# Audio tower: patch embedding, attention, and top-two mixture of experts

A Trainium2 kernel in raw Bass, and a series of changes to it. Each change is traced through the code, then its result is given.

The kernel embeds patches of 128 sequences into 124 tokens each, applies layer norms and attention, then sends every token to two of six experts. Part one is a software pipeline of 36 steps over 32 groups of four sequences. In step `it` each engine handles group `it - s` at stage `s`, and eight PSUM banks are shared between stages. Pool scatters finished records into per-expert rows in DRAM. Part two runs 67 tiles of 512 rows through the expert layers and adds the results into `out`. Order between engines comes from hand-placed semaphores; `bank_read` waits on the first listed use whose group lies in range, then returns.

## The inputs

The reference program's inputs, by name, type and shape:

~~~text
x: float32 [128, 1000, 16]
L0_tok_W: float32 [256, 256]
L0_tok_b: float32 [256]
L0_tok_gamma: float32 [256]
L0_tok_beta: float32 [256]
L0_attn_Wq: float32 [256, 256]
L0_attn_bq: float32 [256]
L0_attn_Wk: float32 [256, 256]
L0_attn_bk: float32 [256]
L0_attn_Wv: float32 [256, 256]
L0_attn_bv: float32 [256]
L0_attn_scale: float32 [1]
L0_ffn_router_w1: float32 [256, 128]
L0_ffn_router_b1: float32 [128]
L0_ffn_router_w2: float32 [128, 6]
L0_ffn_router_b2: float32 [6]
L0_ffn_expert_w1: float32 [6, 256, 256]
L0_ffn_expert_b1: float32 [6, 256]
L0_ffn_expert_w2: float32 [6, 256, 256]
L0_ffn_expert_b2: float32 [6, 256]
L0_ffn_expert_w3: float32 [6, 256, 256]
L0_ffn_expert_b3: float32 [6, 256]
~~~

## The kernel

This version passes the check below. Parts that the changes do not touch are left out, as marked.

~~~python
from contextlib import ExitStack
import numpy as np
import concourse.bass as bass
from concourse import mybir
F32 = mybir.dt.float32
F32R = mybir.dt.float32r
BF16 = mybir.dt.bfloat16
I32 = mybir.dt.int32
U32 = mybir.dt.uint32
ALU = mybir.AluOpType
ACT = mybir.ActivationFunctionType
AX_X = mybir.AxisListType.X
P = 128
BATCH, SEQ, FEAT = 128, 1000, 16
PATCH, STRIDE = 16, 8
TOK = (SEQ - PATCH) // STRIDE + 1
ROWS_X = SEQ * FEAT // P
D = 256
DC = D // P
NE, TOPK = 6, 2
E8 = 8
EPS = 1e-5
GB = 4
G = BATCH // GB
GT = GB * TOK
NTOK = BATCH * TOK
DEPTH = 5
RING = 3
SENT = 4
KEPT = 4
TILE = 512
TB = TILE // P
REGION = NTOK + TILE
NT = (NTOK * TOPK + NE * (TILE - 1)) // TILE
REC = D + E8 + 1
SLOTS = 4
WSLOTS = 2
AHEAD = 2
NCHUNK = NE * 3 * DC
assert NCHUNK == G + DEPTH - 1
SMALL = 2 * DC + D + E8
LN1_N, AV_N, TOPK_N, POS_N = 25, 14, 25, 4
ADDED = 16 * TB
SPARE = NT - NTOK * TOPK // TILE
LAST = 3
LAST_SLOT = (G - LAST) % SENT
FIRST_SENT = 16 * GB * TOPK * len(range(LAST_SLOT, G - LAST, SENT))
ALL_SENT = FIRST_SENT + 16 * GB * TOPK * LAST
ROWS_AT, NEEDS_AT, EXPERTS_AT, ADDS_AT = 12, 17, 19, 20
def wait(eng, sem, value):
    if value <= 0:
        return
    eng.wait_ge(sem, value)
def wait_apart(eng, sem, value, passed):
    eng.wait_ge(sem, value)
    eng.sem_inc(passed, 1)
def audio_tower(nc, x, tok_w, tok_b, tok_gamma, tok_beta, wq, bq, wk, bk, wv, bv, scale,
                rw1, rb1, rw2, rb2, eweights, esmall, out):
    with ExitStack() as ctx:
        def sb(name, shape, dt=F32):
            return ctx.enter_context(nc.sbuf_tensor(name, shape, dt))
        def sem(name):
            return ctx.enter_context(nc.semaphore(name))
        banks = [ctx.enter_context(nc.psum_tensor(f"bank{i}", [P, 512], F32)) for i in range(8)]
        rows_dram = nc.dram_tensor("expert_rows", [NE * REGION + SPARE * TILE, REC], F32, kind="Internal").ap()
        split_dram = nc.dram_tensor("split_weights", [NCHUNK, P, 2 * D], F32, kind="Internal").ap()
# ... lines 67 to 125 left out
        with ExitStack() as part_a:
            def sba(name, shape, dt=F32):
                return part_a.enter_context(nc.sbuf_tensor(name, shape, dt))
# ... lines 129 to 154 left out
        S = {n: sem(n) for n in (
# ... lines 156 to 171 left out
        N_TOK = 16 * 3
        N_CONST = 16 * 13
        def uses(slot, ring):
            return (G - slot + ring - 1) // ring
        def pipeline(step):
            def straight(it):
                def group_of(s):
                    g = it - s
                    return (g, g % RING, g // RING) if 0 <= g < G else None
                step(it, group_of)
            for it in range(G + DEPTH - 1):
                straight(it)
        def write_pads(eng, experts):
            eng.wait_ge(S["table"], 1)
            for e in experts:
                at = eng.value_load(pad_at[0:1, e:e + 1], min_val=0, max_val=NE * REGION)
                eng.dma_start(rows_dram[bass.ds(at, TILE), :].rearrange("(p j) n -> p (j n)", p=P),
                              pad_rows[:].rearrange("p j n -> p (j n)")).then_inc(S["pads_written"], 16)
        def slot_of(it, group_of):
            return it % RING, it // RING
        def bank_read(eng, *uses):
            for s, g, count in uses:
                if 0 <= g < G:
                    eng.wait_ge(s, count)
                    return
        def fetched(slot, rnd):
            return (rnd * (SLOTS // WSLOTS) + slot // WSLOTS + 1) * 16
        def landed(t, slot, rnd):
            return (rnd * (SLOTS // 2) + slot // 2 + 1) * ADDED if t >= 0 else 0
        def tiles(step):
            for t in range(NT + 1):
                step(t, t % SLOTS, t // SLOTS)
        block = ctx.enter_context(nc.Block())
        @block.sync
        def _(sp):
            def const(dst, src):
                sp.dma_start(dst, src).then_inc(S["const_loaded"], 16)
            def load_x(g, slot):
                wait(sp, S["xT_low"], g - RING + 1)
                sp.dma_start(x_in[:, slot, :], x[:, bass.ds(g * (GB * ROWS_X), GB * ROWS_X)]
                             ).then_inc(x_loaded[slot], 16)
            def load_chunk(n, slot, rnd):
                wait(sp, S["w_low"], n - RING + 1)
                sp.dma_start(raw_w[:, slot, :], eweights[bass.ds(n, 1), :, :].rearrange("o p n -> (o p) n")
                             ).then_inc(raw_loaded[slot], 16)
            load_x(0, 0)
            sp.dma_start(proj_raw["tok"][:], tok_w.rearrange("(c p) n -> p c n", p=P)).then_inc(S["tok_loaded"], 16)
            for r in (0, 32):
                sp.dma_start(bias_raw["tok"][r:r + 1, :], tok_b).then_inc(S["tok_loaded"], 16)
            const(wq_raw[:], wq.rearrange("(c p) n -> p c n", p=P))
            const(bias_raw["v"][0:1, :], bv)
            const(rw1_sb[:], rw1.rearrange("(c p) n -> p c n", p=P))
            const(rw2_sb[:], rw2)
            const(rb2_bc[:], rb2.to_broadcast([P, NE]))
            const(rb1_col[:], rb1)
            load_chunk(0, 0, 0)
            def spare_rows(i):
                if i < 2:
                    sp.dma_start(out[NTOK + i * TILE:NTOK + (i + 1) * TILE, :].rearrange("(p j) n -> p j n", p=P),
                                 pad_rows[:, :, 0:D]).then_inc(S["dummy_cleared"], 16)
                else:
                    at = NE * REGION + (i - 2) * TILE
                    src = pad_rows[:] if i % 2 == 0 else xg[:, 0, :, :]
                    sp.dma_start(rows_dram[at:at + TILE, :].rearrange("(p j) n -> p (j n)", p=P),
                                 src.rearrange("p j n -> p (j n)")).then_inc(S["dummy_cleared"], 16)
            sp.wait_ge(S["pool_const"], 18)
            def step(it, group_of):
                slot_it, rnd_it = slot_of(it, group_of)
                if it + 1 < G:
                    load_x(it + 1, (slot_it + 1) % RING)
                if it + 1 < NCHUNK:
                    load_chunk(it + 1, (slot_it + 1) % RING, rnd_it)
                if it == 1:
                    sp.wait_ge(S["bv_ready"], 1)
                    for j in range(GB):
                        sp.dma_start(v_sb[TOK:TOK + 1, j, :], bv_row[:]).then_inc(S["bv_placed"], 16)
                sp.wait_ge(S["w_low"], it + 1)
                sp.wait_ge(S["w_high"], it + 1)
                sp.dma_start(split_dram[bass.ds(it, 1), :, :].rearrange("o p n -> (o p) n"),
                             half_w[:, slot_it, :, :].rearrange("p b n -> p (b n)").bitcast(F32)
                             ).then_inc(w_stored[slot_it], 16)
                if G - 1 <= it < G - 1 + AHEAD:
                    slot = it - (G - 1)
                    for i in range(RING):
                        sp.wait_ge(w_stored[i], 16 * (3 * DC // RING))
                    sp.dma_start(w_sb[slot][:].rearrange("p a c b n -> p (a c) (b n)").bitcast(F32),
                                 split_dram[0:3 * DC, :, :].rearrange("q p n -> p q n")).then_inc(S["first_loaded"], 16)
                    sp.dma_start(small[:, slot, :], esmall[0, :, :]).then_inc(S["first_loaded"], 16)
                if group_of(2):
                    g, slot, rnd = group_of(2)
                    sp.wait_ge(S["av"], g * AV_N + 1 + GB)
                    sp.dma_start(out[bass.ds(g * GT, GT), :].rearrange("(b p) n -> p b n", p=TOK),
                                 h[0:TOK, g % KEPT, :, :]).then_inc(h2_stored[g % KEPT], 16)
                if DEPTH <= it < DEPTH + 2 + SPARE:
                    spare_rows(it - DEPTH)
            pipeline(step)
            def expert_of(t):
                return sp.value_load(exp_tab[0:1, bass.ds(t, 1)], min_val=0, max_val=NE - 1)
            def load_layers(t, layers):
                expert = expert_of(t)
                fresh = sp.value_load(wload_tab[0:1, bass.ds(t, 1)], min_val=0, max_val=1)
                for n in layers:
                    sp.dma_start(w_sb[t % WSLOTS][:, n, :, :, :].rearrange("p c b n -> p c (b n)").bitcast(F32),
                                 split_dram[bass.ds(expert * (3 * DC) + n * DC, DC), :, :].rearrange("q p n -> p q n"),
                                 cond=fresh != 0).then_inc(w_loaded[t % WSLOTS][n], 16)
            def load_small(t):
                expert = expert_of(t)
                fresh = sp.value_load(load_tab[0:1, bass.ds(t, 1)], min_val=0, max_val=1)
                sp.dma_start(small[:, t % SLOTS, :], esmall[bass.ds(expert, 1), :, :].rearrange("o p n -> (o p) n"),
                             cond=fresh != 0).then_inc(small_loaded[t % SLOTS], 16)
            def row_of(t):
                return sp.value_load(row_tab[0:1, bass.ds(t, 1)], min_val=0, max_val=NE * REGION + (SPARE - 1) * TILE)
            def load_rows(slot, row):
                sp.dma_start(xg[:, slot, :, :].rearrange("p j n -> p (j n)"),
                             rows_dram[bass.ds(row, TILE), :].rearrange("(p j) n -> p (j n)", p=P)
                             ).then_inc(rows_loaded[slot], 16)
            def first_tile_rows(t):
                row = row_of(t)
                sp.wait_ge(S["table"], NEEDS_AT)
                need = sp.value_load(need_tab[0:1, t:t + 1], min_val=FIRST_SENT, max_val=ALL_SENT)
                wait_apart(sp, scattered[LAST_SLOT], need, S["sp_passed"])
                load_rows(t, row)
            for i in range(SENT):
                sp.wait_ge(scattered[i], 16 * GB * TOPK * len(range(i, G - LAST, SENT)))
            sp.wait_ge(S["dummy_cleared"], 16 * (2 + SPARE))
            sp.wait_ge(S["table"], ROWS_AT)
            first_tile_rows(0)
            first_tile_rows(1)
            sp.wait_ge(S["table"], EXPERTS_AT)
            sp.wait_ge(S["first_loaded"], 32 * AHEAD)
            for i in range(RING):
                sp.wait_ge(w_stored[i], 16 * (NCHUNK // RING))
            load_small(0)
            load_layers(0, range(3))
# ... lines 306 to 312 left out
            def next_rows(t):
                if t < NT:
                    wait_apart(sp, S["txT_ps"], (t - SLOTS + 1) * 2, S["sp_passed"])
                    wait_apart(sp, S["tail_kept"], (t - SLOTS + 1) * 2, S["sp_passed"])
                    load_rows(t % SLOTS, row_of(t))
# ... lines 318 to 335 left out
        def _(pool):
# ... lines 337 to 368 left out
            def inverse_std(which, ready, g):
                pool.tensor_scalar(vareps[0:TOK, which, :], mv[0:TOK, which, :, 1], EPS, None,
                                   ALU.add).then_inc(ready, 1)
                pool.wait_ge(ready, g * 2 + 1)
                pool.tensor_tensor(rstd[0:TOK, which, :], vareps[0:TOK, which, :], neghalf[0:TOK, :],
                                   ALU.pow).then_inc(ready, 1)
            def scatter(g, pieces):
                slot = g % SENT
                sent = scattered[slot if g < G - LAST else LAST_SLOT]
                for n in pieces:
                    if g == G - 1 and n == GB * TOPK - 1:
                        pool.wait_ge(S["pads_written"], 16 * NE)
                    j, k = divmod(n, TOPK)
                    pool.indirect_dma_start(
                        rows_dram, bass.IndirectOffsetOnAxis(ap=row_i[0:TOK, slot, j, k:k + 1], axis=0),
                        rec[0:TOK, slot, j, :], None).then_inc(sent, 16)
            def step(it, group_of):
                x0, x2, x4, x5 = (group_of(s) for s in (0, 2, 4, 5))
                if x0:
                    g, slot, rnd = x0
                    wait_apart(pool, S["ln1"], g * LN1_N + 2 * GB, S["pool_passed"])
                    inverse_std(0, S["rstd1"], g)
                if x5:
                    scatter(x5[0], range(4, 6))
                if x0:
                    g, slot, rnd = x0
                    wait(pool, S["xn1_ready"], g * GB)
                    wait_apart(pool, S["ln1"], g * LN1_N + 6 * GB, S["pool_passed"])
                    inverse_std(1, S["rstd2"], g)
                if x5:
                    scatter(x5[0], range(6, 8))
                if x2:
                    g, slot, rnd = x2
                    wait(pool, S["xn2_ready"], g * GB)
                    wait_apart(pool, S["av"], g * AV_N + 1 + 3 * GB, S["pool_passed"])
                    inverse_std(2, S["rstd3"], g)
                if x4:
                    g, slot, rnd = x4
                    pool.wait_ge(S["pos"], (g + 1) * POS_N)
                    pool.wait_ge(S["topk"], (g + 1) * TOPK_N)
                    wait_apart(pool, S["xn2_ready"], (g + 1) * GB, S["pool_passed"])
                    scatter(g, range(4 if g < G - 1 else GB * TOPK))
            pipeline(step)
            for i in range(KEPT):
                pool.wait_ge(h2_stored[i], 16 * uses(i, KEPT))
            pool.wait_ge(S["dummy_cleared"], 16 * (2 + SPARE))
            pool.wait_ge(S["table"], ADDS_AT)
            def add_tile(t, slot, rnd):
                if t == 0:
                    return
                s = (slot - 1) % SLOTS
                ys = (slot - 1) % 2
                if t in (2, 3):
                    pool.wait_ge(y_added[1 - ys], ADDED)
                elif t > 3:
                    at = pool.value_load(add_tab[0:1, bass.ds(t - 1, 1)], min_val=ADDED, max_val=NT * ADDED)
                    pool.wait_ge(y_added[1 - ys], at)
                wait_apart(pool, S["y_gated"], t * TB, S["pool_passed"])
                for j in range(TB):
                    pool.indirect_dma_start(
                        out, bass.IndirectOffsetOnAxis(ap=tail[:, s, j, E8:].bitcast(I32), axis=0),
                        yo[:, ys, j, :], None, compute_op=ALU.add).then_inc(y_added[ys], 16)
            tiles(add_tile)
        @block.tensor
        def _(pe):
            pe.wait_ge(S["pool_const"], 20)
            def product(bank, lhs, rhs, first, last):
                for n, (a, b) in enumerate(((0, 0), (0, 1), (1, 0))):
                    mm = pe.matmul(bank, lhs[a], rhs[b], start=(first and n == 0), stop=(last and n == 2))
                return mm
# ... lines 439 to 465 left out
            def step(it, group_of):
                x0, x1, x2, x3, x4 = (group_of(s) for s in range(DEPTH))
                if x1:
                    g, slot, rnd = x1
                    for c in range(DC):
                        bank_read(pe, (S["av"], it - 3, (it - 3) * AV_N + 3 + 2 * c), (S["q_sb"], it - 2, (it - 2) * 2 + 2))
                        for j in range(GB):
                            pe.wait_ge(S["xn1_ready"], g * GB + j + 1)
                            mm = pe.transpose(banks[1 + c][:, j * TOK:(j + 1) * TOK],
                                              xn1[0:TOK, j, c * P:(c + 1) * P], ident[0:TOK, 0:TOK])
                        mm.then_inc(S["xn1T_ps"], 1)
                if x2:
                    g, slot, rnd = x2
                    pe.wait_ge(S["q_sb"], g * 2 + 2)
                    bank_read(pe, (S["rh_sb"], it - 4, it - 3), (S["probs_ready"], it - 3, (it - 3) * GB + GB))
                    for j in range(GB):
                        for c in range(DC):
                            mm = pe.matmul(banks[5][0:TOK, j * TOK:(j + 1) * TOK], qT[:, c, j * TOK:(j + 1) * TOK],
                                           xn1T[:, g % 2, c, j * TOK:(j + 1) * TOK], start=(c == 0), stop=(c == DC - 1))
                    mm.then_inc(S["scores_ps"], 1)
                if x0:
                    g, slot, rnd = x0
                    pe.wait_ge(S["xT_high"], g + 1)
                    pe.wait_ge(S["xT_low"], g + 1)
                    if it == 0:
                        pe.wait_ge(S["proj_low"], 2)
                    for pair in range(2):
                        bank_read(pe, (S["v_ready"], it - 2, (it - 2) * 2 + pair + 1),
                                  (S["ln1"], it - 1, (it - 1) * LN1_N + 2 * GB + 2 + 2 * pair))
                        for j in (0, 1):
                            at = (2 * pair + j) * ROWS_X
                            into = banks[6 + pair][0:TOK, j * D:(j + 1) * D]
                            for c in range(DC):
                                product(into, [t[:, at + c:at + c + TOK] for t in (xT_hi, xT_lo)],
                                        [proj["tok"][:, b, c, :] for b in range(2)], c == 0, False)
                            mm = pe.matmul(into, ones_r[:, 0:TOK], bias_row["tok"][:], start=False, stop=True)
                        mm.then_inc(S["tok_ps"], 1)
                if it == 0:
                    fold()
                if x3:
                    g, slot, rnd = x3
                    for c in range(DC):
                        if c == 0:
                            bank_read(pe, (S["pos"], it - 5, (it - 5) * POS_N + 1), (S["xn2T_sb"], it - 4, (it - 4) * 2 + 1))
                        else:
                            bank_read(pe, (S["pT_sb"], it - 3, it - 2), (S["xn2T_sb"], it - 4, (it - 4) * 2 + 2))
                        for j in range(GB):
                            pe.wait_ge(S["xn2_ready"], g * GB + j + 1)
                            mm = pe.transpose(banks[3 + c][:, j * TOK:(j + 1) * TOK],
                                              rec[0:TOK, g % SENT, j, c * P:(c + 1) * P], ident[0:TOK, 0:TOK])
                        mm.then_inc(S["xn2T_ps"], 1)
                if it == 1:
                    pe.wait_ge(S["proj_low"], 4)
                if x1:
                    g, slot, rnd = x1
                    pe.wait_ge(S["xn1T_sb"], g * 4 + 4)
                    pe.wait_ge(S["xn1T_low"], g * 2 + 2)
                    bank_read(pe, (S["topk"], it - 4, (it - 4) * TOPK_N + 1), (S["q_sb"], it - 2, (it - 2) * 2 + 1))
                    for m in range(DC):
                        for c in range(DC):
                            mm = product(banks[m][:, 0:GT], [proj["q"][:, b, c, m * P:(m + 1) * P] for b in range(2)],
                                         [xn1T_hi[:, c, :], xn1T_lo[:, c, :]], c == 0, c == DC - 1)
                        mm.then_inc(S["q_ps"], 1)
                if x4:
                    g, slot, rnd = x4
                    pe.wait_ge(S["topk"], g * TOPK_N + 18)
                    bank_read(pe, (S["xn2T_sb"], it - 3, (it - 3) * 2 + 1), (S["pos"], it - 5, (it - 5) * POS_N + 1))
                    W = GB * E8
                    pe.matmul(banks[3][0:TOK, 0:W], before[0:TOK, 0:TOK], picked[0:TOK, :], start=True, stop=False,
                              skip_group_check=True)
                    for k in range(1, GB):
                        pe.matmul(banks[3][0:TOK, k * E8:W], ones[0:TOK, 0:TOK], picked[0:TOK, 0:W - k * E8],
                                  start=False, stop=False, skip_group_check=True)
                    for k in range(GB):
                        mm = pe.matmul(banks[3][0:TOK, W:W + E8], ones[0:TOK, 0:TOK], picked[0:TOK, k * E8:(k + 1) * E8],
                                       start=False, stop=(k == GB - 1), skip_group_check=True)
                    mm.then_inc(S["pos_ps"], 1)
                if x2:
                    g, slot, rnd = x2
                    bank_read(pe, (S["xn2T_sb"], it - 3, (it - 3) * 2 + 2), (S["pT_sb"], it - 3, it - 2))
                    for j in range(GB):
                        pe.wait_ge(S["probs_ready"], g * GB + j + 1)
                        mm = pe.transpose(banks[4][0:TOK + 1, j * TOK:(j + 1) * TOK], probs[0:TOK, j, :],
                                          ident[0:TOK, 0:TOK])
                    mm.then_inc(S["pT_ps"], 1)
                if x3:
                    g, slot, rnd = x3
                    pe.wait_ge(S["xn2T_sb"], g * 2 + 2)
                    bank_read(pe, (S["probs_ready"], it - 2, (it - 2) * GB + GB), (S["rh_sb"], it - 4, it - 3))
                    for c in range(DC):
                        mm = pe.matmul(banks[5][:, 0:GT], rw1_sb[:, c, :], xn2T[:, c, :],
                                       start=(c == 0), stop=(c == DC - 1))
                    mm.then_inc(S["rh_ps"], 1)
                if x2:
                    g, slot, rnd = x2
                    pe.wait_ge(S["pT_sb"], g + 1)
                    pe.wait_ge(S["v_ready"], g * 2 + 2)
                    if it == 2:
                        pe.wait_ge(S["bv_placed"], 16 * GB)
                    for pair in range(2):
                        bank_read(pe, ((S["q_sb"], it - 1, (it - 1) * 2 + 2), (S["xn1T_sb"], it - 1, (it - 1) * 4 + 2))[pair],
                                  (S["av"], it - 3, (it - 3) * AV_N + 3 + 2 * pair))
                        for j in (0, 1):
# ... lines 569 to 572 left out
                if x3:
                    g, slot, rnd = x3
                    pe.wait_ge(S["rh_sb"], g + 1)
                    bank_read(pe, (S["q_sb"], it - 1, (it - 1) * 2 + 1), (S["topk"], it - 4, (it - 4) * TOPK_N + 1))
                    for j in range(GB):
                        mm = pe.matmul(banks[0][0:TOK, j * E8:j * E8 + NE], rhT[:, j * TOK:(j + 1) * TOK], rw2_sb[:],
                                       start=True, stop=True)
                    mm.then_inc(S["logits_ps"], 1)
                if x1:
                    g, slot, rnd = x1
                    for pair in range(2):
                        bank_read(pe, (S["ln1"], it, it * LN1_N + 2 * GB + 2 + 2 * pair),
                                  (S["v_ready"], it - 2, (it - 2) * 2 + pair + 1))
                        for j in (0, 1):
# ... lines 587 to 593 left out
            def turn(t, slot, rnd):
                pe.wait_ge(rows_loaded[slot], rnd * 16 + 16)
                for c in range(DC):
                    wait(pe, S["tx_act"], t * 4 - 3 + c)
                    for j in range(TB):
                        mm = pe.transpose(banks[c][:, j * P:(j + 1) * P], xg[:, slot, j, c * P:(c + 1) * P], ident[:])
                    mm.then_inc(S["txT_ps"], 1)
            def layer(slot, n, bank, hi, lo, read, count, done):
                w = w_sb[slot % WSLOTS]
                for m in range(DC):
                    wait(pe, read, count + m)
                    for c in range(DC):
                        for p, (wh, act) in enumerate(((0, hi), (0, lo), (1, hi))):
                            mm = pe.matmul(banks[bank + m][:], w[:, n, c, wh, m * P:(m + 1) * P], act[:, c, :],
                                           start=(c == 0 and p == 0), stop=(c == DC - 1 and p == 2))
                    mm.then_inc(done, 1)
# ... lines 610 to 639 left out
        def _(act):
            def const(dst, src):
                act.dma_start(dst, src).then_inc(S["const_loaded"], 16)
# ... lines 643 to 649 left out
            def high_halves(n):
                act.activation(proj[n][:, 0, :, :], proj_raw[n][:], ACT.Identity).then_inc(S["proj_high"], 1)
            def high_bias(n):
                for r in (0, 32):
                    act.activation(bias_row[n][r:r + 1, :], bias_raw[n][r:r + 1, :], ACT.Identity
                                   ).then_inc(S["proj_high"], 1)
# ... lines 656 to 659 left out
            def step(it, group_of):
# ... lines 661 to 672 left out
                if x4:
                    g, slot, rnd = x4
                    act.wait_ge(S["topk"], g * TOPK_N + 3)
                    act.activation(pexp[0:TOK, :, :], lshift[0:TOK, :, :], ACT.Exp).then_inc(S["gate_exp"], 1)
                if x1:
# ... lines 678 to 686 left out
                if x3:
                    g, slot, rnd = x3
                    act.wait_ge(S["av"], (g + 1) * AV_N)
                    act.wait_ge(S["rstd3"], g * 2 + 2)
                    wait(act, scattered[g % SENT], g // SENT * (16 * GB * TOPK))
                    for j in range(GB):
                        act.activation(rec[0:TOK, g % SENT, j, 0:D], h[0:TOK, g % KEPT, j, :], ACT.Identity,
                                       bias=nmr[0:TOK, 1, j:j + 1], scale=rstd[0:TOK, 2, j:j + 1]
                                       ).then_inc(S["xn2_ready"], 1)
                if x2:
                    g, slot, rnd = x2
                    act.wait_ge(S["score_max"], g + 1)
                    for j in range(GB):
                        act.activation(probs[0:TOK, j, 0:TOK], banks[5][0:TOK, j * TOK:(j + 1) * TOK], ACT.Exp,
                                       bias=negmax[0:TOK, j:j + 1], accum_out=probs[0:TOK, j, TOK:TOK + 1]
                                       ).then_inc(S["probs_ready"], 1)
                if x3:
                    g, slot, rnd = x3
                    for c in range(DC):
                        act.wait_ge(S["xn2T_ps"], g * 2 + c + 1)
                        act.activation(xn2T[:, c, :], banks[3 + c][:, 0:GT], ACT.Identity).then_inc(S["xn2T_sb"], 1)
                if x4:
                    g, slot, rnd = x4
                    act.wait_ge(S["topk"], g * TOPK_N + 15)
                    act.activation(gexp[0:TOK, :], gap[0:TOK, :], ACT.Exp).then_inc(S["gate_exp"], 1)
                if x1:
# ... lines 713 to 715 left out
                    for m in range(DC):
                        act.wait_ge(S["q_ps"], g * 2 + m + 1)
                        act.activation(qT[:, m, :], banks[m][:, 0:GT], ACT.Identity, bias=score_col[:, m:m + 1]
                                       ).then_inc(S["q_sb"], 1)
                if x2:
                    g, slot, rnd = x2
                    act.wait_ge(S["pT_ps"], g + 1)
                    act.activation(pT[0:TOK + 1, :], banks[4][0:TOK + 1, 0:GT], ACT.Identity).then_inc(S["pT_sb"], 1)
                if x3:
                    g, slot, rnd = x3
                    act.wait_ge(S["rh_ps"], g + 1)
                    act.activation(rhT[:], banks[5][:, 0:GT], ACT.Relu, bias=rb1_col[:, 0:1]).then_inc(S["rh_sb"], 1)
                slot_it, rnd_it = slot_of(it, group_of)
                act.wait_ge(raw_loaded[slot_it], rnd_it * 16 + 16)
# ... lines 730 to 749 left out
            def read_rows(t):
                for c in range(DC):
                    act.wait_ge(S["txT_ps"], t * 2 + c + 1)
                    if c == 0:
                        wait(act, S["tx_lo"], t * 2)
                    act.activation(xv[:, c, :], banks[c][:], ACT.Identity).then_inc(S["tx_act"], 1)
                for c in range(DC):
                    act.wait_ge(S["tx_act"], t * 4 + 1 + c)
                    act.activation(x_hi[:, c, :], xv[:, c, :], ACT.Identity).then_inc(S["tx_act"], 1)
# ... lines 759 to 784 left out
        def _(v):
            def low_halves(n, high):
                v.wait_ge(S["proj_high"], high)
                v.tensor_tensor(proj[n][:, 1, :, :], proj_raw[n][:], proj[n][:, 0, :, :].bitcast(F32),
                                ALU.subtract).then_inc(S["proj_low"], 1)
            def low_bias(n, high):
                v.wait_ge(S["proj_high"], high)
                v.tensor_tensor(bias_row[n][32:33, :], bias_raw[n][32:33, :], bias_row[n][32:33, :].bitcast(F32),
                                ALU.subtract).then_inc(S["proj_low"], 1)
# ... lines 794 to 797 left out
            R = slice(0, TOK)
            def embedded(j):
                return banks[6 + j // 2][R, (j % 2) * D:(j % 2 + 1) * D]
            def statistics(which, src, s, at, g):
                for j in range(GB):
                    if which == 0:
                        v.wait_ge(S["tok_ps"], g * 2 + j // 2 + 1)
                    else:
                        v.wait_ge(s, at - GB + 1 + j)
                    v.bn_stats(stats[R, which, j, :], src(j)).then_inc(s, 1)
                for j in range(GB):
                    wait_apart(v, s, at + 1 + j, S["dve_passed"])
                    v.bn_aggr(mv[R, which, j, :], stats[R, which, j, :]).then_inc(s, 1)
# ... lines 811 to 837 left out
            def step(it, group_of):
# ... lines 839 to 856 left out
                if x1:
                    g, slot, rnd = x1
                    for c in range(DC):
                        v.wait_ge(S["xn1T_sb"], g * 4 + 3 + c)
                        v.tensor_tensor(xn1T_lo[:, c, :], xn1T[:, g % 2, c, :], xn1T_hi[:, c, :].bitcast(F32), ALU.subtract
                                        ).then_inc(S["xn1T_low"], 1)
                if x4:
                    top_two(*x4)
                if x0:
                    g, slot, rnd = x0
# ... lines 867 to 875 left out
                if x0:
                    g, slot, rnd = x0
                    at = g * LN1_N
                    for j in range(GB):
                        v.wait_ge(S["ln1"], at + GB + 1 + j)
                        v.scalar_tensor_tensor(out=y[R, j, :], in0=embedded(j), scalar=mv[R, 0, j, 0:1],
                                               in1=gamma_bc[R, :], op0=ALU.subtract, op1=ALU.mult).then_inc(S["ln1"], 1)
                    wait(v, h2_stored[g % KEPT], g // KEPT * 16)
                    wait(v, S["xn2_ready"], (g - KEPT + 1) * GB)
                    v.wait_ge(S["rstd1"], g * 2 + 2)
                    for j in range(GB):
                        v.wait_ge(S["ln1"], at + 2 * GB + 1 + j)
                        v.scalar_tensor_tensor(out=h[R, g % KEPT, j, :], in0=y[R, j, :], scalar=rstd[R, 0, j:j + 1],
                                               in1=beta_bc[R, :], op0=ALU.mult, op1=ALU.add).then_inc(S["ln1"], 1)
                if x0:
                    g, slot, rnd = x0
                    statistics(1, lambda j: h[R, g % KEPT, j, :], S["ln1"], g * LN1_N + 4 * GB, g)
                if x4:
                    gates(*x4)
                if x4:
                    g, slot, rnd = x4
                    at = g * POS_N
                    v.wait_ge(S["pos_ps"], g + 1)
                    wait(v, S["pos"], at)
                    carry = place[R, (slot - 1) % RING, GB, :]
                    v.tensor_tensor(place[R, slot, :, :],
                                    banks[3][R, 0:(GB + 1) * E8].rearrange("p (b e) -> p b e", e=E8),
                                    carry.unsqueeze(1).to_broadcast([TOK, GB + 1, E8]), ALU.add).then_inc(S["pos"], 1)
                if x4 and x4[0] == G - LAST - 1:
                    seen = place[0:1, x4[1], GB, :]
                    v.wait_ge(S["pos"], x4[0] * POS_N + 1)
                    v.tensor_copy(t_seen[:], seen)
                    v.tensor_tensor(t_more[:, 0:NE - 1], seen[:, 1:NE], seen[:, 0:NE - 1], ALU.subtract
                                    ).then_inc(S["seen"], 1)
                if x4:
                    g, slot, rnd = x4
                    at = g * POS_N
                    v.wait_ge(S["pos"], at + 1)
                    v.tensor_tensor(placed[R, :, :, :], onehot[R, :, :, :],
                                    place[R, slot, 0:GB, :].unsqueeze(2).to_broadcast([TOK, GB, TOPK, E8]),
                                    ALU.mult).then_inc(S["pos"], 1)
                    v.wait_ge(S["pos"], at + 2)
                    v.tensor_reduce(rowf[R, :, :], placed[R, :, :, :], AX_X, ALU.add).then_inc(S["pos"], 1)
                    v.wait_ge(S["pos"], at + 3)
                    wait(v, scattered[g % SENT], g // SENT * (16 * GB * TOPK))
                    v.tensor_copy(row_i[R, g % SENT, :, :], rowf[R, :, :]).then_inc(S["pos"], 1)
                if x2:
                    g, slot, rnd = x2
                    v.wait_ge(S["probs_ready"], g * GB + GB)
                    v.reciprocal(rinv[R, :], probs[R, :, TOK]).then_inc(S["av"], 1)
                slot_it, rnd_it = slot_of(it, group_of)
# ... lines 927 to 934 left out
                if x2:
# ... lines 936 to 938 left out
                    for j in range(GB):
                        v.wait_ge(S["av_ps"], g * 2 + j // 2 + 1)
                        v.scalar_tensor_tensor(out=h[R, g % KEPT, j, :],
                                               in0=banks[1 + j // 2][R, (j % 2) * D:(j % 2 + 1) * D],
                                               scalar=rinv[R, j:j + 1], in1=h[R, g % KEPT, j, :],
                                               op0=ALU.mult, op1=ALU.add).then_inc(S["av"], 1)
                    statistics(2, lambda j: h[R, g % KEPT, j, :], S["av"], at + 1 + GB, g)
                if x3:
                    shifted_logits(*x3)
            def group(col):
                return col.unsqueeze(2).to_broadcast([TOK, GB, E8])
            def shifted_logits(g, slot, rnd):
                s = S["topk"]
                at = g * TOPK_N
                v.wait_ge(S["logits_ps"], g + 1)
                v.tensor_tensor(logits[R, :, 0:NE], banks[0][R, 0:GB * E8].rearrange("p (b e) -> p b e", e=E8)[:, :, 0:NE],
                                rb2_bc[R, :].unsqueeze(1).to_broadcast([TOK, GB, NE]), ALU.add).then_inc(s, 1)
                v.wait_ge(s, at + 1)
                v.tensor_reduce(lmax[R, :], logits[R, :, :], AX_X, ALU.max).then_inc(s, 1)
                v.wait_ge(s, at + 2)
                v.tensor_tensor(lshift[R, :, :], logits[R, :, :], group(lmax[R, :]), ALU.subtract).then_inc(s, 1)
            def probabilities(g, slot, rnd):
                s = S["topk"]
                at = g * TOPK_N
                v.wait_ge(S["gate_exp"], g * 2 + 1)
                v.tensor_reduce(psums[R, :], pexp[R, :, :], AX_X, ALU.add).then_inc(s, 1)
                v.wait_ge(s, at + 4)
                v.reciprocal(pinv[R, :], psums[R, :]).then_inc(s, 1)
                v.wait_ge(s, at + 5)
                v.tensor_tensor(pn[R, :, :], pexp[R, :, :], group(pinv[R, :]), ALU.mult).then_inc(s, 1)
                wait_apart(v, s, at + 6, S["dve_passed"])
                for j in range(GB):
                    v.max(mx[R, j, :], pn[R, j, :]).then_inc(s, 1)
            def top_two(g, slot, rnd):
# ... lines 973 to 978 left out
                v.wait_ge(s, at + 14)
                v.tensor_copy(choice[R, :, :], mxi[R, :, 0:TOPK]).then_inc(s, 1)
                v.wait_ge(s, at + 16)
                v.tensor_tensor(onehot[R, :, :, :],
# ... lines 983 to 988 left out
            def gates(g, slot, rnd):
# ... lines 990 to 998 left out
                v.tensor_tensor(gated[R, :, :, :], onehot[R, :, :, :],
                                gate2[R, :, :].unsqueeze(3).to_broadcast([TOK, GB, TOPK, E8]), ALU.mult).then_inc(s, 1)
                v.wait_ge(s, at + 22)
                v.tensor_tensor(rec[R, g % SENT, :, D:D + E8], gated[R, :, 0, :], gated[R, :, 1, :], ALU.add
# ... lines 1003 to 1008 left out
            def made(ins):
                ins.then_inc(s, 1)
                n[0] += 1
                v.wait_ge(s, n[0])
            ends = place[0:1, (G - 1) % RING, GB, :]
            v.wait_ge(S["pos"], G * POS_N)
            made(v.tensor_copy(pad_at[:], ends))
            made(v.tensor_tensor(t_nt[:], ends, t_base[:], ALU.subtract))
# ... lines 1017 to 1048 left out
            v.tensor_copy(wload_tab[:], t_wload[:]).then_inc(s, 1)
            v.tensor_tensor(t_seq[:], t_exp[:], t_ge[:, :, NE - 1], ALU.add).then_inc(S["dve_const"], 1)
            v.wait_ge(S["dve_const"], 3)
            v.tensor_tensor(t_new[:, 1:NT], t_seq[:, 1:NT], t_seq[:, 0:NT - 1], ALU.not_equal
# ... lines 1053 to 1058 left out
            def split_low(lo, val, hi, ready):
                v.tensor_tensor(lo, val, hi.bitcast(F32), ALU.subtract).then_inc(ready, 1)
            def rows_low(t, slot, rnd):
                wait(v, y_added[slot % 2], landed(t - SLOTS, slot, rnd - 1))
                v.wait_ge(S["txT_ps"], t * 2 + 2)
                v.tensor_copy(tail[:, slot, :, 0:E8], xg[:, slot, :, D:D + E8]).then_inc(S["tail_kept"], 1)
                v.tensor_copy(tail[:, slot, :, E8:].bitcast(I32), xg[:, slot, :, D + E8:REC].bitcast(I32)
                              ).then_inc(S["tail_kept"], 1)
                for c in range(DC):
                    v.wait_ge(S["tx_act"], t * 4 + 3 + c)
                    split_low(x_lo[:, c, :], xv[:, c, :], x_hi[:, c, :], S["tx_lo"])
            def split(t, val, hi, lo, made_by, s):
                for m in range(DC):
                    v.wait_ge(made_by, t * 2 + m + 1)
                    v.tensor_copy(hi[:, m, :], val[:, m, :]).then_inc(s, 1)
                    v.wait_ge(s, t * 4 + 2 * m + 1)
                    split_low(lo[:, m, :], val[:, m, :], hi[:, m, :], s)
            def tile_step(t, slot, rnd):
# ... lines 1077 to 1080 left out
                if t >= 1:
                    p, ys = (slot - 1) % SLOTS, (slot - 1) % 2
                    at = (t - 1) * 4
                    wait(v, S["y_gated"], (t - 2) * TB)
                    wait(v, y_added[ys], landed(t - 3, (slot - 3) % SLOTS, rnd - (1 if slot < 3 else 0)))
                    v.wait_ge(small_loaded[p], (rnd - (1 if p == SLOTS - 1 else 0)) * 16 + 16)
                    v.tensor_tensor(gsel[:], tail[:, p, :, 0:E8],
                                    small[:, p, 2 * DC + D:SMALL].unsqueeze(1).to_broadcast([P, TB, E8]),
# ... lines 1089 to 1101 left out
def kernel(**inputs):
# ... lines 1103 to 1105 left out
    def columns(v):
        return np.moveaxis(v.reshape(*v.shape[:-1], DC, P), -1, -2)
# ... lines 1108 to 1124 left out
    for name, v in arrays.items():
        v = np.ascontiguousarray(v)
        feeds[f"in_{name}"] = v
        args.append(nc.dram_tensor(f"in_{name}", v.shape, mybir.dt.from_np(v.dtype), kind="ExternalInput").ap())
    out = nc.dram_tensor("out", [NTOK + 2 * TILE, D], F32, kind="ExternalOutput").ap()
# ... lines 1130 to 1133 left out
~~~

## The check

Each version is built for the chip and then run in the instruction-level simulator with its race detector on. The run must end, and the outputs must be finite and agree with the reference within bounds. A version can fail by a data race (a PSUM bank conflict among them), a semaphore race, a deadlock, NaN or inf, wrong values, a read of memory that it has not written, or a refusal by the build. The simulator fills memory that was never written with NaN and refuses most reads of bytes that still belong to an earlier tile.

## Change 1, to the kernel above

~~~diff
--- before.py
+++ after.py
@@ -477,7 +477,7 @@
                 if x2:
                     g, slot, rnd = x2
                     pe.wait_ge(S["q_sb"], g * 2 + 2)
-                    bank_read(pe, (S["rh_sb"], it - 4, it - 3), (S["probs_ready"], it - 3, (it - 3) * GB + GB))
+                    bank_read(pe, (S["topk"], it - 4, (it - 4) * TOPK_N + 1), (S["probs_ready"], it - 3, (it - 3) * GB + GB))
                     for j in range(GB):
                         for c in range(DC):
                             mm = pe.matmul(banks[5][0:TOK, j * TOK:(j + 1) * TOK], qT[:, c, j * TOK:(j + 1) * TOK],
@@ -506,9 +506,10 @@
                     g, slot, rnd = x3
                     for c in range(DC):
                         if c == 0:
-                            bank_read(pe, (S["pos"], it - 5, (it - 5) * POS_N + 1), (S["xn2T_sb"], it - 4, (it - 4) * 2 + 1))
+                            bank_read(pe, (S["xn2T_sb"], it - 4, (it - 4) * 2 + 1))
                         else:
-                            bank_read(pe, (S["pT_sb"], it - 3, it - 2), (S["xn2T_sb"], it - 4, (it - 4) * 2 + 2))
+                            bank_read(pe, (S["pT_sb"], it - 3, it - 2), (S["pos"], it - 5, (it - 5) * POS_N + 1),
+                                      (S["xn2T_sb"], it - 4, (it - 4) * 2 + 2))
                         for j in range(GB):
                             pe.wait_ge(S["xn2_ready"], g * GB + j + 1)
                             mm = pe.transpose(banks[3 + c][:, j * TOK:(j + 1) * TOK],
@@ -520,7 +521,7 @@
                     g, slot, rnd = x1
                     pe.wait_ge(S["xn1T_sb"], g * 4 + 4)
                     pe.wait_ge(S["xn1T_low"], g * 2 + 2)
-                    bank_read(pe, (S["topk"], it - 4, (it - 4) * TOPK_N + 1), (S["q_sb"], it - 2, (it - 2) * 2 + 1))
+                    bank_read(pe, (S["q_sb"], it - 2, (it - 2) * 2 + 1))
                     for m in range(DC):
                         for c in range(DC):
                             mm = product(banks[m][:, 0:GT], [proj["q"][:, b, c, m * P:(m + 1) * P] for b in range(2)],
~~~

The change moves the tensor engine's `topk` wait from the q products to the score matmuls, where it replaces `rh_sb`, and moves the `pos` wait from `banks[3]` to the `banks[4]` list. Two things are to be checked: whether the logits in `banks[0]` are read before the q products overwrite them, and whether the `place` read of `banks[3]` finishes before the next `rec` transposes write there.

Logits of group `it - 4` enter `banks[0]` in the tensor engine's step `it - 1`. The first `tensor_tensor` of `shifted_logits` reads them and raises `topk` to `(it - 4) * TOPK_N + 1`. The q products run for `it` 1 to 32 and have such logits to spare from `it` 4. In all those steps x2 exists, its scores are issued before the q products, and `topk` is the entry in range. The read therefore comes first. `banks[5]` loses nothing: before those logits the tensor engine passed `pe.wait_ge(S["rh_sb"], g + 1)`, the same count `it - 3`.

`banks[3]` holds positions of group `it - 5` from step `it - 1`. At `c == 1`, `pT_sb` is always in range, so the moved `pos` entry is never picked. Each transpose still waits for `xn2_ready`, and ScalarE writes `rec` only after `act.wait_ge(S["av"], (g + 1) * AV_N)`. For group `it - 3` the thirteen printed ones of those counts come from VectorE's step `it - 1`, behind its own `v.wait_ge(S["pos"], at + 1)`. The `place` read is complete, even at `it` 34, where no scores run.

Verdict: it passes the check.

Result: the version passed the check.

## Change 2, to the kernel above

This one passes the check and is taken as given; later changes start from it.

~~~diff
--- before.py
+++ after.py
@@ -225,18 +225,20 @@
             const(rb2_bc[:], rb2.to_broadcast([P, NE]))
             const(rb1_col[:], rb1)
             load_chunk(0, 0, 0)
-            def spare_rows(i):
-                if i < 2:
+            def spare_rows():
+                for i in range(2):
                     sp.dma_start(out[NTOK + i * TILE:NTOK + (i + 1) * TILE, :].rearrange("(p j) n -> p j n", p=P),
                                  pad_rows[:, :, 0:D]).then_inc(S["dummy_cleared"], 16)
-                else:
-                    at = NE * REGION + (i - 2) * TILE
+                for i in range(SPARE):
+                    at = NE * REGION + i * TILE
                     src = pad_rows[:] if i % 2 == 0 else xg[:, 0, :, :]
                     sp.dma_start(rows_dram[at:at + TILE, :].rearrange("(p j) n -> p (j n)", p=P),
                                  src.rearrange("p j n -> p (j n)")).then_inc(S["dummy_cleared"], 16)
             sp.wait_ge(S["pool_const"], 18)
             def step(it, group_of):
                 slot_it, rnd_it = slot_of(it, group_of)
+                if it == DEPTH:
+                    spare_rows()
                 if it + 1 < G:
                     load_x(it + 1, (slot_it + 1) % RING)
                 if it + 1 < NCHUNK:
@@ -262,8 +264,6 @@
                     sp.wait_ge(S["av"], g * AV_N + 1 + GB)
                     sp.dma_start(out[bass.ds(g * GT, GT), :].rearrange("(b p) n -> p b n", p=TOK),
                                  h[0:TOK, g % KEPT, :, :]).then_inc(h2_stored[g % KEPT], 16)
-                if DEPTH <= it < DEPTH + 2 + SPARE:
-                    spare_rows(it - DEPTH)
             pipeline(step)
             def expert_of(t):
                 return sp.value_load(exp_tab[0:1, bass.ds(t, 1)], min_val=0, max_val=NE - 1)
@@ -542,7 +542,8 @@
                     mm.then_inc(S["pos_ps"], 1)
                 if x2:
                     g, slot, rnd = x2
-                    bank_read(pe, (S["xn2T_sb"], it - 3, (it - 3) * 2 + 2), (S["pT_sb"], it - 3, it - 2))
+                    bank_read(pe, (S["pos"], it - 4, (it - 4) * POS_N + 1), (S["xn2T_sb"], it - 3, (it - 3) * 2 + 2),
+                              (S["pT_sb"], it - 3, it - 2))
                     for j in range(GB):
                         pe.wait_ge(S["probs_ready"], g * GB + j + 1)
                         mm = pe.transpose(banks[4][0:TOK + 1, j * TOK:(j + 1) * TOK], probs[0:TOK, j, :],
@@ -551,7 +552,7 @@
                 if x3:
                     g, slot, rnd = x3
                     pe.wait_ge(S["xn2T_sb"], g * 2 + 2)
-                    bank_read(pe, (S["probs_ready"], it - 2, (it - 2) * GB + GB), (S["rh_sb"], it - 4, it - 3))
+                    bank_read(pe, (S["probs_ready"], it - 2, (it - 2) * GB + GB), (S["topk"], it - 4, (it - 4) * TOPK_N + 1))
                     for c in range(DC):
                         mm = pe.matmul(banks[5][:, 0:GT], rw1_sb[:, c, :], xn2T[:, c, :],
                                        start=(c == 0), stop=(c == DC - 1))
~~~

## Change 3, on top of change 2

~~~diff
--- before.py
+++ after.py
@@ -542,8 +542,7 @@
                     mm.then_inc(S["pos_ps"], 1)
                 if x2:
                     g, slot, rnd = x2
-                    bank_read(pe, (S["pos"], it - 4, (it - 4) * POS_N + 1), (S["xn2T_sb"], it - 3, (it - 3) * 2 + 2),
-                              (S["pT_sb"], it - 3, it - 2))
+                    bank_read(pe, (S["xn2T_sb"], it - 3, (it - 3) * 2 + 2), (S["pT_sb"], it - 3, it - 2))
                     for j in range(GB):
                         pe.wait_ge(S["probs_ready"], g * GB + j + 1)
                         mm = pe.transpose(banks[4][0:TOK + 1, j * TOK:(j + 1) * TOK], probs[0:TOK, j, :],
@@ -552,7 +551,7 @@
                 if x3:
                     g, slot, rnd = x3
                     pe.wait_ge(S["xn2T_sb"], g * 2 + 2)
-                    bank_read(pe, (S["probs_ready"], it - 2, (it - 2) * GB + GB), (S["topk"], it - 4, (it - 4) * TOPK_N + 1))
+                    bank_read(pe, (S["probs_ready"], it - 2, (it - 2) * GB + GB), (S["rh_sb"], it - 4, it - 3))
                     for c in range(DC):
                         mm = pe.matmul(banks[5][:, 0:GT], rw1_sb[:, c, :], xn2T[:, c, :],
                                        start=(c == 0), stop=(c == DC - 1))
@@ -908,9 +907,6 @@
                     v.tensor_copy(t_seen[:], seen)
                     v.tensor_tensor(t_more[:, 0:NE - 1], seen[:, 1:NE], seen[:, 0:NE - 1], ALU.subtract
                                     ).then_inc(S["seen"], 1)
-                if x4:
-                    g, slot, rnd = x4
-                    at = g * POS_N
                     v.wait_ge(S["pos"], at + 1)
                     v.tensor_tensor(placed[R, :, :, :], onehot[R, :, :, :],
                                     place[R, slot, 0:GB, :].unsqueeze(2).to_broadcast([TOK, GB, TOPK, E8]),
~~~

The change restores the `xn2T_sb` and `rh_sb` waits in two `bank_read` calls and places the `placed`, `rowf` and `row_i` steps under the `G - LAST - 1` condition. Two things are to be checked: whether `banks[4]` has been read before the `probs` transposes overwrite it, and whether `pos` advances by `POS_N`, with `row_i` written, for every group.

The `c == 1` transposes of group `it - 3` fill `banks[4]`, and ScalarE's second `xn2T` activation reads it and raises `xn2T_sb` to `(it - 3) * 2 + 2`. From `it` 3 on, `bank_read` waits for exactly that count before the `probs` transposes, so this place holds.

The condition `x4[0] == G - LAST - 1` is true for group 28 alone. Every other group raises `pos` once, at `place`, instead of `POS_N` = 4 times, and leaves `row_i` unwritten. In step 4, Pool brings `rstd1` to 10 for groups 0 to 4, then stops at `pool.wait_ge(S["pos"], (g + 1) * POS_N)` for group 0: it needs 4 and `pos` is 1.

VectorE goes on to step 5, where `v.wait_ge(S["rstd1"], g * 2 + 2)` for group 5 needs 12. The missing two belong to Pool's step 5, behind its `pos` wait. The next `pos` increment, group 1's `place`, stands behind VectorE's `rstd1` wait. Neither engine can move. `wait(v, S["pos"], at)` would also block group 1, but it stands later in that step.

Verdict: it deadlocks.

Result: the version deadlocked.

~~~text
DeadlockException: Deadlock detected!
simulate(): machine quiescent with 5 timeline(s) still parked — deadlock:
  Core 0: DVE waits for PL, PL waits for DVE.
  Core 0: DVE is stuck at I-28426 (EventSemaphore, just before kernel.py:888): rstd1 (Sem116) is 10 and must be >= 12. PL I-11160 (TensorScalarPtr, kernel.py:370) would add 1, but comes 11 instructions after I-11144, where PL is stuck; 53 more instructions would add to it.
  Core 0: PL is stuck at I-11144 (EventSemaphore, just before kernel.py:382): pos (Sem147) is 1 and must be >= 4. DVE I-28468 (TensorTensor, kernel.py:901) would add 1, but comes 25 instructions after I-28426, where DVE is stuck; 33 more instructions would add to it.
[cut]
~~~

## Change 4, on top of change 2

~~~diff
--- before.py
+++ after.py
@@ -407,10 +407,10 @@
                     pool.wait_ge(S["pos"], (g + 1) * POS_N)
                     pool.wait_ge(S["topk"], (g + 1) * TOPK_N)
                     wait_apart(pool, S["xn2_ready"], (g + 1) * GB, S["pool_passed"])
-                    scatter(g, range(4 if g < G - 1 else GB * TOPK))
+                    scatter(g, range(3 if g < G - 1 else GB * TOPK))
             pipeline(step)
-            for i in range(KEPT):
-                pool.wait_ge(h2_stored[i], 16 * uses(i, KEPT))
+            for i in range(RING):
+                pool.wait_ge(h2_stored[i], 16 * uses(i, RING))
             pool.wait_ge(S["dummy_cleared"], 16 * (2 + SPARE))
             pool.wait_ge(S["table"], ADDS_AT)
             def add_tile(t, slot, rnd):
@@ -477,7 +477,7 @@
                 if x2:
                     g, slot, rnd = x2
                     pe.wait_ge(S["q_sb"], g * 2 + 2)
-                    bank_read(pe, (S["rh_sb"], it - 4, it - 3), (S["probs_ready"], it - 3, (it - 3) * GB + GB))
+                    bank_read(pe, (S["topk"], it - 4, (it - 4) * TOPK_N + 1), (S["probs_ready"], it - 3, (it - 3) * GB + GB))
                     for j in range(GB):
                         for c in range(DC):
                             mm = pe.matmul(banks[5][0:TOK, j * TOK:(j + 1) * TOK], qT[:, c, j * TOK:(j + 1) * TOK],
@@ -542,8 +542,7 @@
                     mm.then_inc(S["pos_ps"], 1)
                 if x2:
                     g, slot, rnd = x2
-                    bank_read(pe, (S["pos"], it - 4, (it - 4) * POS_N + 1), (S["xn2T_sb"], it - 3, (it - 3) * 2 + 2),
-                              (S["pT_sb"], it - 3, it - 2))
+                    bank_read(pe, (S["xn2T_sb"], it - 3, (it - 3) * 2 + 2), (S["pT_sb"], it - 3, it - 2))
                     for j in range(GB):
                         pe.wait_ge(S["probs_ready"], g * GB + j + 1)
                         mm = pe.transpose(banks[4][0:TOK + 1, j * TOK:(j + 1) * TOK], probs[0:TOK, j, :],
@@ -552,7 +551,7 @@
                 if x3:
                     g, slot, rnd = x3
                     pe.wait_ge(S["xn2T_sb"], g * 2 + 2)
-                    bank_read(pe, (S["probs_ready"], it - 2, (it - 2) * GB + GB), (S["topk"], it - 4, (it - 4) * TOPK_N + 1))
+                    bank_read(pe, (S["probs_ready"], it - 2, (it - 2) * GB + GB), (S["rh_sb"], it - 4, it - 3))
                     for c in range(DC):
                         mm = pe.matmul(banks[5][:, 0:GT], rw1_sb[:, c, :], xn2T[:, c, :],
                                        start=(c == 0), stop=(c == DC - 1))
~~~

The change shortens the first `scatter` range to three pieces, counts `h2_stored` over `RING`, and alters three `bank_read` calls. Two things are to be checked: whether the `scatter` calls for each group together send all `GB * TOPK` pieces that `scattered` waits count, and whether each awaited `h2_stored` total equals what the stores indexed by `g % KEPT` deliver.

Pool sends a group's pieces in three calls: x4 gives `range(3)`, and x5 one step later gives `range(4, 6)` and `range(6, 8)`. Piece 3 is in none of them for groups 0 to 30. Each piece adds 16, so group 0 leaves `scattered[0]` at 112, while the waits count 16 * 4 * 2 = 128 per use of a slot.

Group 4 reuses slot 0. In step 7 ScalarE reaches `wait(act, scattered[g % SENT], g // SENT * (16 * GB * TOPK))` with `g` = 4 and needs 128. `xn2_ready` stays at 16. In the same step Pool handles x2 = group 5 and stops at `wait(pool, S["xn2_ready"], g * GB)`, needing 20. The next increments of `scattered[0]` come from group 4's own scatter in Pool's step 8, behind that wait. ScalarE waits for Pool and Pool for ScalarE.

The second place is also broken. Stores use `g % KEPT`, giving 8 per slot, or 128; `uses(i, RING)` is 11, 11, 10, asking 176, 176, 160. Those waits follow the pipeline, so the circle in step 7 is met first.

Verdict: it deadlocks.

Result: the version deadlocked.

~~~text
DeadlockException: Deadlock detected!
simulate(): machine quiescent with 32 timeline(s) still parked — deadlock:
  core 0 I-11264: parked on SemWait { wait: SyncWait { sync_type: semaphore, id: 138, ant_name: Some("xn2_ready"), wait_mode: sem_ge_imm, wait_value: Some(20), wait_reg: None }, receive_overhead_ns: 8 }
  core 0 I-136: parked on SemWait { wait: SyncWait { sync_type: semaphore, id: 109, ant_name: Some("w_low"), wait_mode: sem_ge_imm, wait_value: Some(8), wait_reg: None }, receive_overhead_ns: 0 }
  core 0 I-14939: parked on DeviceAcquire { device: Engine { engine: PE, component: WAIT_STAGE }, role: OTHER, parts: DeviceParts { mask: 65535, mode: 0 } }
[cut]
~~~

## Change 5, on top of change 2

~~~diff
--- before.py
+++ after.py
@@ -542,8 +542,7 @@
                     mm.then_inc(S["pos_ps"], 1)
                 if x2:
                     g, slot, rnd = x2
-                    bank_read(pe, (S["pos"], it - 4, (it - 4) * POS_N + 1), (S["xn2T_sb"], it - 3, (it - 3) * 2 + 2),
-                              (S["pT_sb"], it - 3, it - 2))
+                    bank_read(pe, (S["xn2T_sb"], it - 3, (it - 3) * 2 + 2), (S["pT_sb"], it - 3, it - 2))
                     for j in range(GB):
                         pe.wait_ge(S["probs_ready"], g * GB + j + 1)
                         mm = pe.transpose(banks[4][0:TOK + 1, j * TOK:(j + 1) * TOK], probs[0:TOK, j, :],
@@ -552,7 +551,7 @@
                 if x3:
                     g, slot, rnd = x3
                     pe.wait_ge(S["xn2T_sb"], g * 2 + 2)
-                    bank_read(pe, (S["probs_ready"], it - 2, (it - 2) * GB + GB), (S["topk"], it - 4, (it - 4) * TOPK_N + 1))
+                    bank_read(pe, (S["probs_ready"], it - 2, (it - 2) * GB + GB), (S["rh_sb"], it - 4, it - 3))
                     for c in range(DC):
                         mm = pe.matmul(banks[5][:, 0:GT], rw1_sb[:, c, :], xn2T[:, c, :],
                                        start=(c == 0), stop=(c == DC - 1))
~~~

The change drops the `pos` wait before the `probs` transposes, leaving `xn2T_sb` first, and makes `rh_sb` instead of `topk` the fallback before the `rh_ps` matmuls. Two things are to be checked: whether the `xn2T` read of `banks[4]` is complete before the `probs` transposes write it, and whether the previous contents of `banks[5]` are always read before the `rh_ps` matmuls overwrite them.

The `c == 1` transposes of group `it - 3` write `banks[4]` earlier in the same step. ScalarE's second `xn2T` activation reads that bank and raises `xn2T_sb` to `(it - 3) * 2 + 2`. The `probs` transposes run for `it` 2 to 33. From 3 on, `it - 3` is 0 to 30, so the first entry is in range and waits for exactly that count. At `it` 2 no entry is in range, nor was one in the version it starts from. The older `pT` read was awaited in the previous step by `pe.wait_ge(S["pT_sb"], g + 1)`.

The `rh_ps` matmuls run for `it` 3 to 34. Through 33, the scores of group `it - 2` are the last contents of `banks[5]`. `probs_ready` is in range, and `(it - 2) * GB + GB` covers all four Exp activations that read them. At 34, `it - 2` equals `G`, so `rh_sb` is picked with group 30 and count 31. No scores ran in that step, so the last contents are group 30's, and the Relu activation that read them raised `rh_sb` to 31.

Verdict: it passes the check.

Result: the version passed the check.
